# A change to a kernel

A Trainium2 kernel in raw Bass. Each change is traced through the code before it is run; then its result is given, and at the end why.

## The inputs

From the reference program:

~~~python
kernel_name = 'mk_vit_tower_cls_d2_tok_img1024_r4_761f64'
~~~

The reference program's inputs, by name, type and shape:

~~~text
x: float32 [16, 3, 96, 96]
cls_tok: float32 [1, 1, 256]
L0_tok_Wp: float32 [768, 256]
L0_tok_bp: float32 [256]
L0_tok_ln1_g: float32 [768]
L0_tok_ln1_b: float32 [768]
L0_tok_ln2_g: float32 [256]
L0_tok_ln2_b: float32 [256]
L0_attn_Wq: float32 [256, 256]
L0_attn_bq: float32 [256]
L0_attn_Wk: float32 [256, 256]
L0_attn_bk: float32 [256]
L0_attn_Wv: float32 [256, 256]
L0_attn_bv: float32 [256]
L0_attn_Wo: float32 [256, 256]
L0_attn_bo: float32 [256]
L0_ffn_centroids: float32 [8, 256]
L0_ffn_ln_g: float32 [8, 256]
L0_ffn_ln_b: float32 [8, 256]
L0_ffn_w1: float32 [8, 1024, 256]
L0_ffn_b1: float32 [8, 1024]
L0_ffn_w2: float32 [8, 256, 1024]
L0_ffn_b2: float32 [8, 256]
L1_attn_w_q: float32 [256, 256]
L1_attn_w_k: float32 [256, 256]
L1_attn_w_v: float32 [256, 256]
L1_attn_w_o: float32 [256, 256]
L1_ffn_router_w: float32 [256, 8]
L1_ffn_router_b: float32 [8]
L1_ffn_w1: float32 [8, 256, 2048]
L1_ffn_w2: float32 [8, 1024, 256]
~~~

## The kernel

This version passes the check below. Parts that the changes do not touch are left out, as marked.

~~~python
from contextlib import ExitStack
import numpy as np
import concourse.bass as bass
from concourse import mybir
P = 128
IMAGES, CHANNELS, SIDE, PATCH = 16, 3, 96, 16
GRID = SIDE // PATCH
SEQ = GRID * GRID + 1
TOKENS = IMAGES * SEQ
TILES = -(-TOKENS // P)
ROWS = TILES * P
D = 256
DC = D // P
PD = PATCH * PATCH * CHANNELS
PC = PD // P
HEADS, HD = 16, 16
PAIRS = IMAGES // 2
PW = 2 * SEQ
# ... lines 19 to 33 left out
SCALE = HD ** -0.5
# ... lines 35 to 43 left out
def constant_columns():
    p = np.arange(P)[:, None]
    token = np.arange(ROWS).reshape(TILES, P).T
# ... lines 47 to 57 left out
    tables = {
        "ident": np.eye(P),
# ... lines 60 to 66 left out
        "of_image": (image[:, :, None] == np.arange(IMAGES)).reshape(P, -1),
# ... lines 68 to 70 left out
        "first": (valid[:, :, None] * (EXPERTS - np.arange(EXPERTS))).reshape(P, -1),
        "full": np.broadcast_to(WIN * np.arange(1, 1 + SPILLS), (P, SPILLS)),
        "own_window": np.broadcast_to(WIN * own_block - 1, (P, EXPERTS)),
        "to_spill": np.broadcast_to(WIN * (STATIC - own_block), (P, EXPERTS)),
        "last_slot": WIN * LAST_BLOCK + p,
        "upto": np.broadcast_to(np.tril(np.ones((EXPERTS, EXPERTS))).reshape(-1), (P, EXPERTS * EXPERTS)),
        "slot": np.broadcast_to(1 + np.arange(WIN), (P, WIN)),
        "window": np.broadcast_to(np.arange(SPILLS + 2), (P, SPILLS + 2)),
    }
    row_tables = {
        "image_of": (flat // SEQ)[None, :] == np.arange(IMAGES)[:, None],
        "patch_row": np.pad(np.stack([(flat % SEQ == 0), (flat % SEQ != 0)]), ((0, IMAGES - 2), (0, 0))),
    }
    where, at = {}, 0
    for name, table in tables.items():
        where[name] = (at, at + table.shape[1])
        at += table.shape[1]
    join = lambda ts: np.concatenate([np.asarray(t, np.float32) for t in ts.values()], 1)
# ... lines 89 to 95 stand in the diff
            return ctx.enter_context(nc.sbuf_tensor(name, shape, dt))
        def sem(name):
            return ctx.enter_context(nc.semaphore(name))
        slots_in = nc.dram_tensor("slots_in", [SLOTS, D], F32)
        slots_out = nc.dram_tensor("slots_out", [SLOTS, D], F32)
        slot_row = nc.dram_tensor("slot_row", [P, TILES], F32)
        cst = sb("cst", [P, CONST.shape[1]])
        def table(name, rows=P):
            a, b = CONST_AT[name]
            return cst[0:rows, a:b]
        cst_rows = sb("cst_rows", CONST_ROWS.shape)
        image_of, patch_row = cst_rows[:, 0:ROWS], cst_rows[0:2, ROWS:2 * ROWS]
        ident = table("ident")
        identb = sb("identb", [P, P], BF16)
        causal_b = sb("causal_b", [P, 8 * SEQ], BF16)
        earlier_b = sb("earlier_b", [P, P], BF16)
        ones_b = sb("ones_b", [P, P], BF16)
        arena = sb("arena", [P, RING0 * SLOT0])
        late = arena[:, EARLY0 * SLOT0:]
        patches = late[:, 0:TILES * PD].rearrange("p (t d) -> p t d", d=PD)
        wide = late[:, TILES * PD:TILES * PD + IMAGES * D]
        rest = late[:, TILES * PD + IMAGES * D:]
        patchT = wide[:, 0:PC * ROWS].rearrange("p (t c n) -> p t c n", c=PC, n=P)
        vD = wide[0:PW].rearrange("p (i d) -> p i d", d=D)
        wp_s = sb("wp_s", [P, PC, D])
        ln1_s = sb("ln1_s", [P, 2, PC])
        sums_s = sb("sums_s", [2, D])
# ... lines 123 to 126 left out
        bp_s = sb("bp_s", [P, D])
# ... lines 128 to 173 left out
        qr, kr = (patches[:].rearrange("p t d -> p (t d)")[:, i * DC * ROWS:(i + 1) * DC * ROWS].rearrange("p (c n) -> p c n", n=ROWS)
# ... lines 175 to 205 left out
        wpg_s = rest[:, 0:PC * D].rearrange("p (c n) -> p c n", n=D)
# ... lines 207 to 218 left out
        psum = ctx.enter_context(nc.psum_tensor("psum", [P, 8, 512], F32))
        block = None
        S = {}
        def s(name):
            if name not in S:
                S[name] = sem(name)
            return S[name]
        class Chain:
            def __init__(self, eng, name):
                self.eng, self.sem, self.n, self.base = eng, s(name), 0, 0
            def __call__(self, ins):
                ins.then_inc(self.sem, 1)
                self.n += 1
                self.eng.wait_ge(self.sem, self.base + self.n)
            def post(self, ins):
                ins.then_inc(self.sem, 1)
                self.n += 1
                return self.n
            def until(self, ticket):
                self.eng.wait_ge(self.sem, ticket)
            def loop(self, index, per):
                self.start, self.per = self.n, per
                self.base = index * per
            def again(self, offset):
                self.n = self.start + offset
            def end(self, count):
                self.base, self.n = 0, self.start + count
# ... lines 246 to 258 stand in the diff
            sp.dma_start(cst[:, CONST_FIRST:], const[:, CONST_FIRST:]).then_inc(s("in_const"), 16)
            sp.dma_start(cst_rows[:, 0:ROWS], const_rows[:, 0:ROWS]).then_inc(s("in_const"), 16)
            sp.dma_start(wo0_s[:], wo0[:]).then_inc(s("in_attn0"), 16)
            sp.dma_start(bo0_s[:], bo0.rearrange("(a d) -> a d", a=1).to_broadcast([P, D])).then_inc(s("in_attn0"), 16)
            sp.dma_start(cent_s[:], cent[:]).then_inc(s("in_moe0"), 16)
            sp.dma_start(par_s[:, 0:EXPERTS, :], par_0.rearrange("e p n -> p e n")).then_inc(s("in_moe0"), 16)
            sp.dma_start(b2_last, b2_0[EXPERTS - 1:EXPERTS, :].to_broadcast([P, D])).then_inc(s("in_moe0"), 16)
            sp.dma_start(wa1_s[:], wa1[:]).then_inc(s("in_attn1"), 16)
            sp.dma_start(router_s[:], router[:]).then_inc(s("in_moe1"), 16)
            sp.dma_start(routerb_s[:], router_b.rearrange("(a d) -> a d", a=1).to_broadcast([P, EXPERTS])).then_inc(s("in_moe1"), 16)
        def loads_gpsimd(pool):
            pool.dma_start(cst_rows[0:2, ROWS:], const_rows[0:2, ROWS:]).then_inc(s("in_rows"), 16)
            pool.dma_start(cls_s[:], cls_ln2b[:]).then_inc(s("in_rows"), 16)
            for dst, src in ((bp_s, bp), (ln2g_s, ln2_g)):
                pool.dma_start(dst[:], src.rearrange("(a d) -> a d", a=1).to_broadcast([P, D])).then_inc(s("in_rows"), 16)
        def zeros_sync(sp):
            sp.wait_ge(s("zeros"), 1)
            for slots in (slots_in, slots_out):
                sp.dma_start(slots[:, :].rearrange("(w p) d -> p w d", p=P),
                             zero[:].rearrange("p (o d) -> p o d", o=1).to_broadcast([P, SLOTS // P, D])).then_inc(s("slots_zeroed"), 16)
# ... lines 279 to 304 left out
        def rows_scalar(act, layer):
            kind, dst = (1, xd) if layer == 0 else (0, x)
            act.wait_ge(s("shift_ready"), 1 + 2 * layer)
            for i in range(ON_SCALAR):
                nc.scalar.activation(dst[:, i, :], h[:, i, :], ACT.Identity, bias=shift_both[:, kind, i:i + 1],
                                     scale=rstd_both[:, kind, i:i + 1]).then_inc(s("rows_normed"), 1)
        EMBED_STAGES = [("patch", 0), ("weights", 0), ("y", 0), ("h", 0), ("y", 1), ("shift", 0), ("y", 2), ("h", 1), ("y", 3), ("shift", 1),
                        ("h", 2), ("y", 4), ("shift", 2), ("h", 3), ("h", 4), ("x", 3), ("x", 4)]
        EMBED_POWERS = [("patch", 0), ("patch", 1), ("y", 0), ("patch", 2), ("h", 0), ("patch", 3), ("y", 1), ("y", 2), ("patch", 4), ("h", 1),
                        ("y", 3), ("h", 2), ("y", 4), ("h", 3), ("h", 4)]
        POWERS_OF = {"patch": 0, "y": 1, "h": 2}
# ... lines 316 to 318 left out
        def embed_vector(dve, do):
# ... lines 320 to 325 left out
                return sc[:, i % 2, 0, 0:D]
            def mean_of(kind, i):
                return mv3[:, POWERS_OF[kind], i, 0:1]
            def rstd_of(kind, i):
                return rstd3[:, POWERS_OF[kind], i:i + 1]
            def statistics(kind, i, src, groups=1):
                width = src.shape[-1] // groups
                for g in range(groups):
                    counted = do.post(nc.vector.bn_stats(stats[:, i, g, :], src[:, g * width:(g + 1) * width]))
                do.until(counted)
                do(nc.vector.bn_aggr(mv3[:, POWERS_OF[kind], i, :], stats[:, i, 0:groups, :]))
                nc.vector.tensor_scalar(veps3[:, POWERS_OF[kind], i:i + 1], mv3[:, POWERS_OF[kind], i, 1:2], EPS, None,
                                        ALU.add).then_inc(s("veps_ready"), 1)
            def power_done(kind, i):
                dve.wait_ge(s("rstd_ready"), EMBED_POWERS.index((kind, i)) + 1)
            for stage, i in EMBED_STAGES:
                if stage == "patch":
                    dve.wait_ge(s(f"in_patch{i}"), 16)
# ... lines 344 to 358 stand in the diff
                    dve.wait_ge(s("y_ps"), i + 1)
                    nc.vector.scalar_tensor_tensor(out=x[:, i, :], in0=tile_bank(i), scalar=rstd_of("patch", i), in1=bp_s[:],
                                                   op0=ALU.mult, op1=ALU.add).then_inc(s("y_read"), 1)
                    dve.wait_ge(s("y_read"), i + 1)
                    statistics("y", i, x[:, i, :])
                elif stage == "h":
                    power_done("y", i)
                    do(nc.vector.tensor_tensor(rstd_of("y", i), rstd_of("y", i), table("is_patch")[:, i:i + 1], ALU.mult))
                    do(nc.vector.scalar_tensor_tensor(out=centred(i), in0=x[:, i, :], scalar=mean_of("y", i), in1=ln2g_s[:],
                                                      op0=ALU.subtract, op1=ALU.mult))
                    dve.wait_ge(s("cls_ps"), i + 1 + i % 2)
                    nc.vector.scalar_tensor_tensor(out=h[:, i, :], in0=centred(i), scalar=rstd_of("y", i), in1=row_bank(i),
                                                   op0=ALU.mult, op1=ALU.add).then_inc(s("h_made"), 1)
                    dve.wait_ge(s("h_made"), i + 1)
                    statistics("h", i, h[:, i, :])
                elif stage == "shift":
                    power_done("h", i)
                    nc.vector.scalar_tensor_tensor(out=shift3[:, i:i + 1], in0=rstd_of("h", i), scalar=-1.0, in1=mean_of("h", i),
                                                   op0=ALU.mult, op1=ALU.mult).then_inc(s("shift3_ready"), 1)
                else:
                    power_done("h", i)
                    nc.vector.tensor_scalar(x[:, i, :], h[:, i, :], mean_of("h", i), rstd_of("h", i),
                                            ALU.subtract, ALU.mult).then_inc(s("x_normed"), 1)
# ... lines 382 to 395 left out
        def embed_gpsimd(pool):
            pool.wait_ge(s("in_first"), 16)
            measured, varied = 0, 0
            for kind, i in EMBED_POWERS:
                k = POWERS_OF[kind]
                if kind == "patch" and i > 0:
                    varied += 1
                    pool.wait_ge(s("patch_var"), varied)
                    nc.gpsimd.tensor_scalar(veps3[:, k, i:i + 1], patch_var[:, i:i + 1], EPS, None, ALU.add).then_inc(s("pool_own"), 1)
                    pool.wait_ge(s("pool_own"), varied)
                else:
                    measured += 1
                    pool.wait_ge(s("veps_ready"), measured)
                nc.gpsimd.tensor_tensor(rstd3[:, k, i:i + 1], veps3[:, k, i:i + 1], table("minus_half")[:, 0:1],
                                        ALU.pow).then_inc(s("rstd_ready"), 1)
        def two_banks(c):
            b = 2 * (c % 2)
            return psum[:, b:b + 2, :].rearrange("p b n -> p (b n)")[:, 0:ROWS]
# ... lines 414 to 434 stand in the diff
                                     scale=rstd3[:, POWERS_OF["h"], i:i + 1]).then_inc(s("x_scaled"), 1)
        def constants_scalar(act):
            act.wait_ge(s("in_const"), 32)
            nc.scalar.activation(earlier_b[:], table("earlier"), ACT.Copy)
# ... lines 439 to 445 stand in the diff
            else:
                pe.wait_ge(s("x_normed"), i + 1 - EMBED_ON_SCALAR)
            for c in range(DC):
                last = nc.tensor.transpose(bank(turned_bank(i))[:, c * P:(c + 1) * P], x[:, i, c * P:(c + 1) * P], ident)
            last.then_inc(s("turned_ps"), 1)
        def turn_embedded_scalar(act, i):
            act.wait_ge(s("turned_ps"), i + 1)
            nc.scalar.activation(xT[:, :, i * P:(i + 1) * P], bank(turned_bank(i))[:, 0:DC * P].rearrange("p (c n) -> p c n", n=P),
# ... lines 454 to 465 stand in the diff
                    last = nc.tensor.matmul(tile_bank(i), patchT[:, i, c, :], wpg_s[:, c, :], start=(c == 0), stop=(c == PC - 1))
                last.then_inc(s("y_ps"), 1)
            def row_constants(i):
                if i == 0:
                    pe.wait_ge(s("in_rows"), 64)
# ... lines 471 to 493 stand in the diff
            for i in range(EMBED_ON_SCALAR):
                turn_embedded_tensor(pe, i)
        def turn_tensor(pe, i, layer):
            pe.wait_ge(s("h_added"), layer * TILES + i + 1)
            for c in range(DC):
                last = nc.tensor.transpose(psum[:, i, c * P:(c + 1) * P], h[:, i, c * P:(c + 1) * P], ident)
            last.then_inc(s("turned_ps"), 1)
        def turn_scalar(act, dst, turned):
            for i in range(TILES):
                act.wait_ge(s("turned_ps"), turned * TILES + i + 1)
                nc.scalar.activation(dst[:, :, i * P:(i + 1) * P], psum[:, i, 0:DC * P].rearrange("p (c n) -> p c n", n=P),
                                     ACT.Copy).then_inc(s("turned"), 1)
        swapped = patches[:].rearrange("p t d -> p (t d)")[:, 2 * DC * ROWS:2 * DC * ROWS + 4 * HALF].rearrange("p (s n) -> p s n", n=HALF)
        def bank(b, parts=P):
            return psum[0:parts, b, :]
        def keep_warm(pe, b, count):
            for _ in range(count):
                nc.tensor.matmul(bank(b)[:, 0:8 * SEQ], identb[:], causal_b[:], start=True, stop=True)
        def attention(layer):
# ... lines 513 to 521 left out
                return [("qk", g, c, half) for c in range(DC) for g in (Q, K)]
            by_key = [("t", p) for p in range(PAIRS)]
            if layer == 0:
                units = values[0:2] + queries_keys(0) + by_key[0:4] + values[2:4] + by_key[4:8] + queries_keys(1)
            else:
                units = values + queries_keys(0) + by_key + queries_keys(1)
            banks = 6 if layer == 0 else 8
            def read_count(upto, kind):
                return sum(unit[0] == kind for unit in units[:upto + 1])
            def unit_psum(n, parts=P):
                return psum[0:parts, unit_bank(n), :]
            def unit_bank(n):
                return 4 + n - LATE if layer == 0 and n >= LATE else n % banks
            LATE = len(units) - len(queries_keys(1))
            def project_tensor(pe, first=0, end=len(units)):
                for n in range(first, end):
                    unit = units[n]
                    if n >= banks and (layer == 1 or n < LATE + 2):
# ... lines 540 to 548 stand in the diff
                        turn_embedded_tensor(pe, 4)
                    if layer == 0 and n == 10:
                        pe.wait_ge(s("turned"), TILES)
                    if unit[0] == "t":
                        p = unit[1]
                        pe.wait_ge(s("v_read" + L), DC * (p // (PAIRS // 2) + 1))
                        for j in range(2):
                            for c in range(DC):
                                last = nc.tensor.transpose(
                                    unit_psum(n, PW)[:, j * D + c * P:j * D + (c + 1) * P],
                                    vT[:, c, 2 * p + j, :, :].rearrange("p o k -> p (o k)"), ident)
                    else:
                        _, g, c, half = unit
                        for k in range(DC):
                            last = nc.tensor.matmul(unit_psum(n)[:, 0:HALF], weights[:, k, g, c * P:(c + 1) * P],
                                                    src[:, k, half * HALF:(half + 1) * HALF], start=(k == 0), stop=(k == DC - 1))
                    last.then_inc(s("unit" + L), 1)
            def values_twice(c, half):
                return vT[:, c, half * IMAGES // 2:(half + 1) * IMAGES // 2, :, :]
            def twice(tokens):
                return tokens.rearrange("p (i o k) -> p i o k", o=1, k=SEQ).to_broadcast([P, IMAGES // 2, 2, SEQ])
# ... lines 570 to 580 left out
            def rotate_vector(dve, half):
                images = lambda a: a.rearrange("p (i k) -> p i k", k=SEQ)
                over_images = lambda name: table(name).rearrange("p (o k) -> p o k", o=1).to_broadcast([P, IMAGES // 2, SEQ])
# ... lines 584 to 608 left out
            def project_scalar(act):
                for n, unit in enumerate(units):
# ... lines 611 to 623 left out
                    if unit[0] == "t":
# ... lines 625 to 630 left out
                        nc.scalar.activation(vD[:, 2 * p:2 * p + 2, :], unit_psum(n, PW).rearrange("p (j d) -> p j d", d=D),
                                             ACT.Copy).then_inc(s("t_read" + L), 1)
            def scores_psum(buf):
                return psum[:, 2 * buf:2 * buf + 2, 0:8 * SEQ]
            def scores_tensor(pe, p, buf):
# ... lines 636 to 639 left out
                for c in range(DC):
                    columns = slice(c * 4 * SEQ, (c + 1) * 4 * SEQ)
                    for j in range(2):
                        rows = slice(64 * j, 64 * j + QPAD)
                        for r in range(2):
                            if layer == 0:
                                block = slice(64 * r, 64 * r + QPAD)
                                nc.tensor.matmul(bank(2 * buf + r)[rows, columns], identb[block, block], causal_b[block, columns],
                                                 start=True, stop=False)
                            last = nc.tensor.matmul(bank(2 * buf + r)[rows, columns], qW[64 * r:64 * r + 64, buf, c, j, :],
# ... lines 650 to 654 left out
            def turn_probs_tensor(pe, p, buf):
# ... lines 656 to 658 left out
                for g in range(8):
                    last = nc.tensor.transpose(bank(4 + g // 4, PW)[:, (g % 4) * P:(g % 4 + 1) * P],
                                               prob[:, buf, 2 * g:2 * g + 2, :].rearrange("p a k -> p (a k)"), ident)
                last.then_inc(s("pT_ps"), 1)
            def output_tensor(pe, p, buf):
                pe.wait_ge(s("pT_ready"), done + p + 1)
                pe.wait_ge(s("vM_ready"), done + p + 1)
                dst = bank(6 + buf)
                for g in range(8):
                    r, c, hp = g // 4, (g // 2) % 2, g % 2
                    row = 64 * r + 32 * hp
                    for j in range(2):
                        nc.tensor.matmul(dst[row:row + 32, c * PW + j * SEQ:c * PW + (j + 1) * SEQ],
                                         vM[:, buf, j, c * P + row:c * P + row + 32],
                                         pT[:, buf, g, 64 * j:64 * j + SEQ], start=True, stop=True, tile_position=(0, row))
                    last = nc.tensor.matmul(dst[row:row + 32, (DC + c) * PW:(DC + c + 1) * PW], table("head2", PW)[:, 0:2 * HD],
                                            pT[:, buf, g, :].rearrange("p (j q) -> p j q", j=2)[:, :, 0:SEQ],
                                            start=True, stop=True, tile_position=(0, row))
                last.then_inc(s("o_ps"), 1)
            def tensor(pe):
# ... lines 679 to 705 left out
                def finish(i):
# ... lines 707 to 709 left out
                    for c in range(DC):
                        if layer == 0:
                            last = nc.tensor.matmul(tile_bank(i), oT[:, c, i * P:(i + 1) * P], wo0_s[:, c, :], start=(c == 0), stop=(c == DC - 1))
                        else:
                            last = nc.tensor.transpose(tile_bank(i)[:, c * P:(c + 1) * P], oT[:, c, i * P:(i + 1) * P], ident)
# ... lines 715 to 726 left out
            def softmax_vector(dve, p, buf):
# ... lines 728 to 733 left out
                nc.vector.tensor_tensor(heads(sc[:, buf]), heads(scores_psum(buf)),
                                        smax[:, buf].rearrange("p r (n o) -> p r n o", o=1).to_broadcast([P, 2, 8, SEQ]),
                                        ALU.subtract).then_inc(s("sc_read"), 1)
            def output_vector(dve, p, buf):
                dve.wait_ge(s("o_ps"), done + p + 1)
                nc.vector.reciprocal(srec[:], bank(6 + buf)[:, DC * PW:2 * DC * PW]).then_inc(s("srec"), 1)
                dve.wait_ge(s("srec"), done + p + 1)
                dst = oT[:, :, bass.ds(p * PW, PW)]
                raw = bank(6 + buf)[:, 0:DC * PW].rearrange("p (c n) -> p c n", n=PW)
                rec = srec[:].rearrange("p (c n) -> p c n", n=PW)
                if layer == 0:
                    nc.vector.tensor_tensor(dst, raw, rec, ALU.mult).then_inc(s("o_read"), 1)
# ... lines 746 to 772 left out
            def spread_gpsimd(pool, p, buf):
# ... lines 774 to 777 left out
                for c in range(DC):
                    last = nc.gpsimd.tensor_tensor(
                        kM[:, buf, c, :, :, :],
                        kr[:, c, bass.ds(p * PW, PW)].rearrange("p (j o k) -> p j o k", o=1, k=SEQ).to_broadcast([P, 2, 4, SEQ]),
                        table("head4").rearrange("p (o a u) -> p o a u", o=1, u=1).to_broadcast([P, 2, 4, SEQ]), ALU.mult)
# ... lines 783 to 795 left out
            def mask_values_scalar(act, p, buf):
                act.wait_ge(s("o_read"), read + p - 1)
                of_heads = lambda a, odd: a.rearrange("p j (n a d) -> p (j n) a d", a=2, d=HD)[:, :, odd, :]
                for odd in range(2):
                    last = nc.scalar.activation(of_heads(vM[:, buf], odd), of_heads(vD[:, bass.ds(p * 2, 2), :], odd), ACT.Copy,
                                                scale=table("head2", PW)[:, odd * HD:odd * HD + 1])
                last.then_inc(s("vM_ready"), 1)
            def scalar(act):
                def step(p, buf):
# ... lines 805 to 807 left out
                    nc.scalar.activation(prob[:, buf].rearrange("p n k -> p (n k)"), sc[:, buf].rearrange("p r n -> p (r n)"), ACT.Exp,
                                         scale=SCALE if layer == 0 else qk_scale[:, 0:1]).then_inc(s("exp"), 1)
# ... lines 810 to 816 left out
                    nc.scalar.activation(pT[:, buf], psum[0:PW, 4:6, :].rearrange("p b (g n) -> p (b g) n", n=P),
                                         ACT.Copy).then_inc(s("pT_ready"), 1)
# ... lines 819 to 830 left out
        def moe(layer):
            L = f"_m{layer}"
            F1 = FF * (1 + layer)
            w1, w2 = (w1_0, w2_0) if layer == 0 else (w1_1, w2_1)
# ... lines 835 to 858 left out
            def logits_tensor(pe):
                def logits(i):
                    pe.wait_ge(s("turned"), (1 + layer) * TILES + i + 1)
                    for c in range(DC):
                        last = nc.tensor.matmul(bank(7)[:, i * EXPERTS:(i + 1) * EXPERTS], xT[:, c, i * P:(i + 1) * P],
# ... lines 864 to 873 left out
                ranks = bank(5)[:, 0:(TILES + 1) * EXPERTS]
                nc.tensor.matmul(ranks, earlier_b[:], hot[:].rearrange("p t e -> p (t e)"), start=True, stop=False)
                for u in range(TILES):
                    last = nc.tensor.matmul(ranks[:, (u + 1) * EXPERTS:].rearrange("p (t e) -> p t e", e=EXPERTS), ones_b[:],
                                            hot[:, u:u + 1, :].to_broadcast([P, TILES - u, EXPERTS]), start=False, stop=(u == TILES - 1))
                last.then_inc(s("ranks"), 1)
                keep_warm(pe, 4, 4)
            def route_vector(dve, do):
                T8 = [P, TILES, EXPERTS]
                per_expert = lambda a: a.rearrange("p (o e) -> p o e", o=1).to_broadcast(T8)
                per_row = lambda a: a.rearrange("p (t o) -> p t o", o=1).to_broadcast(T8)
# ... lines 885 to 887 left out
                logits = bank(7)[:, 0:TILES * EXPERTS].rearrange("p (t e) -> p t e", e=EXPERTS)
# ... lines 889 to 911 left out
                ranks = bank(5)[:, 0:TILES * EXPERTS].rearrange("p (t e) -> p t e", e=EXPERTS)
# ... lines 913 to 917 left out
                counts = bank(5)[:, TILES * EXPERTS:(TILES + 1) * EXPERTS]
                c5 = cmp[:, 0:EXPERTS * SPILLS].rearrange("p (e t) -> p e t", t=SPILLS)
                placed = do.post(nc.vector.tensor_tensor(mark, rank[:], per_expert(table("own_window")), ALU.add))
                do(nc.vector.tensor_tensor(c5, counts.rearrange("p (e o) -> p e o", o=1).to_broadcast([P, EXPERTS, SPILLS]),
                                           table("full").rearrange("p (o t) -> p o t", o=1).to_broadcast([P, EXPERTS, SPILLS]), ALU.is_gt))
                do(nc.vector.reduce_sum(nwin[:], c5, AX.X))
                c8 = cmp[:, EXPERTS * SPILLS:EXPERTS * (SPILLS + EXPERTS)].rearrange("p (e f) -> p e f", f=EXPERTS)
                do(nc.vector.tensor_tensor(c8, table("upto").rearrange("p (e f) -> p e f", f=EXPERTS),
                                           nwin[:].rearrange("p (o f) -> p o f", o=1).to_broadcast([P, EXPERTS, EXPERTS]), ALU.mult))
# ... lines 927 to 937 left out
            def tables_vector(dve, do):
                cw = cmp[:, 0:(SPILLS + 2) * EXPERTS].rearrange("p (w e) -> p w e", e=EXPERTS)
                do(nc.vector.tensor_tensor(cw, wend[:].rearrange("p (o e) -> p o e", o=1).to_broadcast([P, SPILLS + 2, EXPERTS]),
                                           table("window").rearrange("p (w o) -> p w o", o=1).to_broadcast([P, SPILLS + 2, EXPERTS]), ALU.is_le))
# ... lines 942 to 962 left out
            def route_scalar(act):
                rows_scalar(act, layer)
                if layer == 0:
                    act.wait_ge(s("shift_ready"), 2)
                    for i in range(TILES):
                        nc.scalar.activation(x[:, i, :], h[:, i, :], ACT.Identity, bias=shift_both[:, 0, i:i + 1],
                                             scale=rstd_both[:, 0, i:i + 1]).then_inc(s("skip_normed"), 1)
                act.wait_ge(s("gate_in"), 1 + layer)
                if layer == 0:
                    nc.scalar.activation(gate[:], gate[:], ACT.Exp, scale=-1.0).then_inc(s("gate_exp"), 1)
# ... lines 973 to 1007 left out
            def load_b2(sp, e, b):
                if layer == 0:
                    sp.dma_start(b2_s[:, b, :], b2_0[bass.ds(e, 1), :].to_broadcast([P, D])).then_inc(s(f"b2_in{b}"), 16)
            def weights_sync(sp):
# ... lines 1012 to 1019 left out
                sp.dma_start(slot_of_token, slot_row.rearrange("p t -> (p t)").rearrange("(a n) -> a n", a=1).to_broadcast([P, ROWS])).then_inc(s("row_in"), 16)
# ... lines 1021 to 1032 left out
                def load(w, u, b, slot, spilt):
# ... lines 1034 to 1036 left out
                    if layer == 0:
                        sp.wait_ge(s("hid_ready" + L), (w - 1) * FC)
                        sp.dma_start(par_s[:, EXPERTS if b == 1 else STATIC, :], par_0[bass.ds(e, 1), :, :].rearrange("e p n -> (e p) n")).then_inc(s(f"par_in{b}"), 16)
# ... lines 1040 to 1053 left out
            def turned_rows(b):
                return bank(7 * b)[:, 0:DC * P]
            def expert_tensor(pe):
# ... lines 1057 to 1063 left out
                def turn_rows(b, arrived, taken):
                    pe.wait_ge(s(f"xw_in{b}" + L), arrived)
                    pe.wait_ge(s("xwT_ready" + L), taken)
                    for c in range(DC):
                        last = nc.tensor.transpose(turned_rows(b)[:, c * P:(c + 1) * P], xw[:, b, c * P:(c + 1) * P], ident)
                    last.then_inc(s("xw_used" + L), 1)
                def hidden(rows, slot, hids):
                    w1v = w1_slot(slot).rearrange("p (k f) -> p k f", f=F1)
                    for f in range(FC):
# ... lines 1073 to 1076 left out
                        for part in range(1 + layer):
                            for k in range(DC):
                                last = nc.tensor.matmul(bank(1 + f % 4)[:, part * WIN:(part + 1) * WIN],
# ... lines 1080 to 1082 left out
                def output(into, slot, hids):
                    w2v = w2_slot(slot).rearrange("p (f n) -> p f n", n=D)
                    for f in range(FC):
                        pe.wait_ge(s("hid_ready" + L), hids + f + 1)
                        last = nc.tensor.matmul(bank(into)[:, 0:D], hid[:, f, :], w2v[:, f, :], start=(f == 0), stop=(f == FC - 1))
# ... lines 1088 to 1123 left out
                for i in range(TILES):
                    nc.tensor.matmul(bank(1 + i)[:, 0:D], in_last[:, i * P:(i + 1) * P], zw_last[:], start=True, stop=True).then_inc(s("y_moe"), 1)
            def expert_vector(dve, do):
# ... lines 1127 to 1139 left out
                def gated(b, acts):
                    for f in range(FC):
                        dve.wait_ge(s("act_ready" + L), acts + f + 1)
                        nc.vector.tensor_tensor(hid[:, f, :], bank(1 + f % 4)[:, WIN:2 * WIN], act_a[:, f % 2, :],
                                                ALU.mult).then_inc(s("hid_ready" + L), 1)
                def rows_back(b, done, stored_count, b2_count):
# ... lines 1146 to 1148 left out
                    if layer == 0:
                        dve.wait_ge(s(f"b2_in{b}"), b2_count)
                        nc.vector.tensor_tensor(zw[:, b, :], bank(5 + b)[:, 0:D], b2_s[:, b, :], ALU.add).then_inc(s("z_ready" + L), 1)
                    else:
                        nc.vector.tensor_copy(zw[:, b, :], bank(5 + b)[:, 0:D]).then_inc(s("z_ready" + L), 1)
# ... lines 1154 to 1192 left out
                if layer == 0:
                    dve.wait_ge(s("in_moe0"), 48)
                    nc.vector.tensor_tensor(zw_last[:], bank(0)[:, 0:D], b2_last, ALU.add).then_inc(s("z_last"), 1)
                else:
                    nc.vector.tensor_copy(zw_last[:], bank(0)[:, 0:D]).then_inc(s("z_last"), 1)
                    do.until(add_gathered(TILES - 1))
                return add_gathered
            def expert_scalar(act):
                def window(acts, done, gains):
                    for f in range(FC):
                        act.wait_ge(s("hid_ps" + L), acts + f + 1)
                        src = bank(1 + f % 4)[:, 0:WIN]
# ... lines 1205 to 1233 left out
        def weight_means_vector(dve):
            dve.wait_ge(s("wsum_ps"), 1)
            nc.vector.tensor_copy(wraw[:], bank(7)[:, 484:504]).then_inc(s("wraw"), 1)
        def weight_scales_vector(dve, do):
# ... lines 1238 to 1241 left out
            for a, columns in enumerate((cent_s, router_s)):
                nc.vector.tensor_tensor(columns[:], columns[:], wbar[:, a:a + 1, :].to_broadcast([P, DC, EXPERTS]),
# ... lines 1244 to 1257 left out
        def quant_weights_tensor(pe):
# ... lines 1259 to 1261 left out
            for a, columns in enumerate((cent_s, router_s)):
                for c in range(DC):
                    nc.tensor.matmul(bank(7)[:, 484 + a * EXPERTS:484 + (a + 1) * EXPERTS], table("ones"), columns[:, c, :],
                                     start=(c == 0), stop=(c == DC - 1))
            nc.tensor.matmul(bank(7)[:, 500:504], table("ones"), wsum[:], start=True, stop=True).then_inc(s("wsum_ps"), 1)
        def image_sums(kinds):
            return bank(7)[:, 0:kinds * IMAGES].rearrange("p (a m) -> p a m", m=IMAGES)
        def of_tokens_vector(dve, do, tag, kinds, into):
# ... lines 1270 to 1272 left out
            for a in range(kinds):
                last = do.post(nc.vector.tensor_tensor(picked[:, :, a, :], own, image_sums(kinds)[:, a:a + 1, :].to_broadcast([P, TILES, IMAGES]),
# ... lines 1275 to 1277 left out
        def gains_vector(dve, do, top, scale):
            do(nc.vector.tensor_tensor(amax[:], high[:], scale, ALU.mult))
# ... lines 1280 to 1283 left out
            return nc.vector.scalar_tensor_tensor(out=act_s[:], in0=act_s[:], scalar=top, in1=scale, op0=ALU.mult, op1=ALU.mult)
# ... lines 1285 to 1329 left out
        def out_statistics(dve, do, tiles):
            for i in tiles:
                dve.wait_ge(s("finished_a1"), i + 1)
                counted = do.post(nc.vector.bn_stats(stats[:, i, 0, :], tile_bank(i)))
                if i < 2:
                    do.post(nc.vector.tensor_reduce(high[:, i:i + 1], tile_bank(i), AX.X, ALU.max))
            return counted
        def quant_out_vector(dve, do):
# ... lines 1338 to 1345 left out
            extreme = lambda into, i, op: do.post(nc.vector.tensor_reduce(into[:, i:i + 1], tile_bank(i), AX.X, op))
# ... lines 1347 to 1365 left out
            round_vector(dve, do, "_o1", lambda i: nc.vector.tensor_scalar(z[:, i, :], tile_bank(i), tokstat[:, i, 0:1], act_s[:, i:i + 1],
                                                                          ALU.subtract, ALU.mult))
        def quant_tensor(pe, tag):
# ... lines 1369 to 1373 left out
            for a, values in enumerate(statistics):
                for i in range(TILES):
                    last = nc.tensor.matmul(image_sums(2)[:, a, :], values[:, i:i + 1].to_broadcast([P, P]),
# ... lines 1377 to 1379 left out
            if tag == "_x1":
                pe.wait_ge(s("spread"), 1)
                for i in range(TILES):
                    last = nc.tensor.transpose(two_banks(0)[:, i * P:(i + 1) * P], spread[:, i, :], ident)
                last.then_inc(s("invT_ps"), 1)
            for i in range(TILES):
# ... lines 1386 to 1388 left out
                for c in range(DC):
                    last = nc.tensor.transpose(turned_bf16(i)[:, c * P:(c + 1) * P], xqb[:, i, c * P:(c + 1) * P], identb[:])
# ... lines 1391 to 1393 left out
        def turned_bf16(i):
            return psum[:, 5 + i % 2, :].bitcast(BF16)[:, 0:DC * P]
        def centre_rows_scalar(act):
            for i in range(TILES):
                act.wait_ge(s("row_mean"), i + 1)
                nc.scalar.activation(x[:, i, :], h[:, i, :], ACT.Identity, bias=mv[:, i, 0:1], scale=-1.0).then_inc(s("centred_rows"), 1)
        def quant_scalar(act, tag):
            def scaled(i):
                if tag == "_x1":
                    made = nc.scalar.activation(z[:, i, :], x[:, i, :], ACT.Copy, scale=act_s[:, i:i + 1])
                else:
                    made = nc.scalar.activation(z[:, i, :], tile_bank(i), ACT.Identity, bias=shift_both[:, 0, i:i + 1], scale=act_s[:, i:i + 1])
                made.then_inc(s("scaled" + tag), 1)
            def channel_major(i):
                act.wait_ge(s("xqT_ps" + tag), i + 1)
                nc.scalar.activation(xTb[:, :, i * P:(i + 1) * P], turned_bf16(i).rearrange("p (c n) -> p c n", n=P),
                                     ACT.Copy).then_inc(s("xqT" + tag), 1)
            act.wait_ge(s("gain" + tag), 1)
            scaled(1)
            if tag == "_x1":
                nc.scalar.activation(spread[:], inv_s[:].rearrange("p (t o) -> p t o", o=1).to_broadcast([P, TILES, P]),
                                     ACT.Copy).then_inc(s("spread"), 1)
            scaled(3)
            for i in range(TILES):
                channel_major(i)
                if i == 0 and tag == "_x1":
                    act.wait_ge(s("invT_ps"), 1)
                    nc.scalar.activation(invT[:], two_banks(0), ACT.Copy).then_inc(s("invT_ready"), 1)
# ... lines 1422 to 1475 left out
        def _(pe):
# ... lines 1477 to 1487 left out
            for i in range(TILES):
                pe.wait_ge(s("xqT_o1"), i + 1)
                for c in range(DC):
                    last = nc.tensor.matmul(tile_bank(i), xTb[:, c, i * P:(i + 1) * P], wq1_s[:, c, 3, :], start=(c == 0), stop=(c == DC - 1))
# ... lines 1492 to 1495 left out
        def _(dve):
            do = Chain(dve, "dve_own")
            embed_vector(dve, do)
            def add_projection(i):
                dve.wait_ge(s("finished_a0"), i + 1)
                return nc.vector.tensor_tensor(h[:, i, :], tile_bank(i), h[:, i, :], ALU.add)
# ... lines 1502 to 1507 left out
            def add_expert(i):
                do.until(add_gathered(i))
                dve.wait_ge(s("y_moe"), i + 1)
                return nc.vector.scalar_tensor_tensor(out=h[:, i, :], in0=bank(1 + i)[:, 0:D], scalar=gate[:, i:i + 1], in1=h[:, i, :],
# ... lines 1512 to 1517 left out
            def add_projection1(i):
                dve.wait_ge(s("y_attn1"), i + 1)
                return nc.vector.scalar_tensor_tensor(out=h[:, i, :], in0=tile_bank(i), scalar=rsmall[:, i:i + 1], in1=h[:, i, :],
# ... lines 1521 to 1524 left out
            for i in range(TILES):
                dve.wait_ge(s("y_moe"), TILES + i + 1)
                nc.vector.scalar_tensor_tensor(out=h[:, i, :], in0=bank(1 + i)[:, 0:D], scalar=gate[:, i:i + 1], in1=h[:, i, :],
                                               op0=ALU.mult, op1=ALU.add).then_inc(s("out_ready"), 1)
def kernel(**inputs):
    import concourse.bacc as bacc
    from concourse.bass_utils import run_bass_kernel_spmd
    a = {k: np.asarray(v) for k, v in inputs.items()}
    def rows(w):
        return w.reshape(w.shape[0] // P, P, *w.shape[1:]).swapaxes(0, 1)
    def col(v):
        return v.reshape(-1, P).T
    patches = a["x"].reshape(IMAGES, CHANNELS, GRID, PATCH, GRID, PATCH).transpose(0, 2, 4, 3, 5, 1).reshape(IMAGES, SEQ - 1, PD)
    xp = np.zeros((ROWS, PD), np.float32)
    xp[:TOKENS].reshape(IMAGES, SEQ, PD)[:, 1:] = patches
    wq, wk, wv = a["L0_attn_Wq"], a["L0_attn_Wk"], a["L0_attn_Wv"]
    bq, bk, bv = a["L0_attn_bq"], a["L0_attn_bk"], a["L0_attn_bv"]
    e1 = a["L0_ffn_w1"].transpose(0, 2, 1).reshape(EXPERTS, DC, P, FF).transpose(0, 2, 1, 3)
    e2 = a["L0_ffn_w2"].transpose(0, 2, 1).reshape(EXPERTS, FC, P, D).transpose(0, 2, 1, 3)
    f1 = a["L1_ffn_w1"].reshape(EXPERTS, DC, P, 2 * FF).transpose(0, 2, 1, 3)
    f2 = a["L1_ffn_w2"].reshape(EXPERTS, FC, P, D).transpose(0, 2, 1, 3)
# ... lines 1546 to 1552 stand in the diff
        "bp": a["L0_tok_bp"],
        "ln2_g": a["L0_tok_ln2_g"],
        "const": CONST,
        "const_rows": CONST_ROWS,
        "wa0": np.stack([rows(w.T) for w in (wq, wk, wv)], 2),
        "ba0": np.stack([col(b) for b in (bq, bk, bv)], 1),
        "wo0": rows(a["L0_attn_Wo"].T),
        "bo0": a["L0_attn_bo"],
        "cent": rows(a["L0_ffn_centroids"].T),
        "w1_0": e1.reshape(EXPERTS, P, DC * FF),
        "w2_0": e2.reshape(EXPERTS, P, FC * D),
        "par_0": np.concatenate([by_expert(a["L0_ffn_ln_g"]), by_expert(a["L0_ffn_ln_b"]), by_expert(a["L0_ffn_b1"])], 2),
        "b2_0": a["L0_ffn_b2"],
        "wa1": np.stack([rows(a[f"L1_attn_w_{n}"].T) for n in "qkvo"], 2),
        "router": rows(a["L1_ffn_router_w"]),
        "router_b": a["L1_ffn_router_b"],
        "w1_1": f1.reshape(EXPERTS, P, DC * 2 * FF),
        "w2_1": f2.reshape(EXPERTS, P, FC * D),
# ... lines 1571 to 1578 left out
    vit_tower(nc, *args.values(), out)
    got = run_bass_kernel_spmd(nc, [arrays], core_ids=[0])
    return got.results[0]["out"].reshape(IMAGES, SEQ, D)
~~~

## The check

Each version is built for the chip and then run in the instruction-level simulator with its race detector on. The run must end, and the outputs must be finite and agree with the reference within bounds. A version can fail by a data race, a semaphore race, a deadlock, NaN or inf, wrong values, a read of memory that it has not written, or a refusal by the build. The simulator fills memory that was never written with NaN and refuses most reads of bytes that still belong to an earlier tile.

## Change 1, to the kernel above

~~~diff
--- before.py
+++ after.py
@@ -89,7 +89,7 @@
     return join(tables), join(row_tables), where
 CONST, CONST_ROWS, CONST_AT = constant_columns()
 CONST_FIRST = P + 2 * TILES
-def vit_tower(nc, xp, xpT, cls_ln2b, Wp, ln1, bp, ln2_g, const, const_rows, wa0, ba0, wo0, bo0, cent, w1_0, w2_0, par_0, b2_0,
+def vit_tower(nc, xp, cls_ln2b, Wp, ln1, bp, ln2_g, const, const_rows, wa0, ba0, wo0, bo0, cent, w1_0, w2_0, par_0, b2_0,
               wa1, router, router_b, w1_1, w2_1, out):
     with ExitStack() as ctx:
         def sb(name, shape, dt=F32):
@@ -246,13 +246,11 @@
         for name in ("dve_own", "act_own", "pool_own"):
             s(name)
         def loads(sp):
+            sp.dma_start(cst[:, 0:CONST_FIRST], const[:, 0:CONST_FIRST]).then_inc(s("in_first"), 16)
+            sp.dma_start(patches[:, 0, :], xp[:, 0, :]).then_inc(s("in_patch0"), 16)
             sp.dma_start(wp_s[:], Wp[:]).then_inc(s("in_embed"), 16)
             sp.dma_start(ln1_s[:], ln1[:]).then_inc(s("in_embed"), 16)
-            sp.dma_start(patches[:, 0, :], xp[:, 0, :]).then_inc(s("in_patch0"), 16)
-            sp.dma_start(cst[:, 0:CONST_FIRST], const[:, 0:CONST_FIRST]).then_inc(s("in_first"), 16)
-            sp.dma_start(patchT[:, 0], xpT[:, 0]).then_inc(s("in_turned0"), 16)
             for i in range(1, TILES):
-                sp.dma_start(patchT[:, i], xpT[:, i]).then_inc(s(f"in_patch{i}"), 16)
                 sp.dma_start(patches[:, i, :], xp[:, i, :]).then_inc(s(f"in_patch{i}"), 16)
             sp.dma_start(wa0_s[:], wa0[:]).then_inc(s("in_attn0"), 16)
             sp.dma_start(ba0_s[:], ba0[:]).then_inc(s("in_attn0"), 16)
@@ -344,15 +342,15 @@
                     statistics("patch", i, patches[:, i, :], groups=3)
                 elif stage == "weights":
                     dve.wait_ge(s("sums_ps"), 1)
-                    nc.vector.tensor_copy(sums_s[:], bank(4, 2)[:, 0:D]).then_inc(s("sums"), 1)
+                    nc.vector.tensor_copy(sums_s[:], bank(0, 2)[:, 0:D]).then_inc(s("sums"), 1)
                     dve.wait_ge(s("sums_ps"), 2)
                     for c in range(PC):
                         dve.wait_ge(s("wpg_ready"), c + 1)
-                        nc.vector.scalar_tensor_tensor(out=wpg_s[:, c, :], in0=bank(3)[:, 0:D], scalar=-1.0 / PD, in1=wpg_s[:, c, :],
+                        nc.vector.scalar_tensor_tensor(out=wpg_s[:, c, :], in0=bank(1)[:, 0:D], scalar=-1.0 / PD, in1=wpg_s[:, c, :],
                                                        op0=ALU.mult, op1=ALU.add).then_inc(s("wp_centred"), 1)
                     dve.wait_ge(s("in_rows"), 64)
                     dve.wait_ge(s("sums_ps"), 3)
-                    nc.vector.tensor_tensor(bp_s[:], bank(2)[:, 0:D], bp_s[:], ALU.add).then_inc(s("bias_row"), 1)
+                    nc.vector.tensor_tensor(bp_s[:], bank(5)[:, 0:D], bp_s[:], ALU.add).then_inc(s("bias_row"), 1)
                     dve.wait_ge(s("bias_row"), 1)
                 elif stage == "y":
                     power_done("patch", i)
@@ -414,21 +412,39 @@
         def row_bank(i):
             return psum[:, 5 + (i + 1) // 2, (i + 1) % 2 * D:(i + 1) % 2 * D + D]
         def tile_bank(i):
-            return psum[:, i, 0:D]
+            return psum[:, i % 2, 0:D]
+        TURN = PC // 2
+        def patch_bank(g):
+            return psum[:, 2 + g % 3, 0:TURN * P]
+        def patch_part(g):
+            return patchT[:, g // 2, g % 2 * TURN:(g % 2 + 1) * TURN, :]
         def embed_scalar(act, do):
             junk = prob[:].rearrange("p b n k -> p (b n k)")[:, 0:PD]
-            act.wait_ge(s("in_embed"), 32)
-            for c in range(PC):
-                nc.scalar.activation(wpg_s[:, c, :], wp_s[:, c, :], ACT.Copy, scale=ln1_s[:, 0, c:c + 1]).then_inc(s("wpg_ready"), 1)
-            act.wait_ge(s("in_first"), 16)
-            nc.scalar.activation(identb[:], ident, ACT.Copy)
-            for i in range(1, TILES):
-                act.wait_ge(s(f"in_patch{i}"), 32)
+            def turn_copies(i):
+                for g in (2 * i, 2 * i + 1):
+                    act.wait_ge(s("patchT_ps"), g + 1)
+                    nc.scalar.activation(patch_part(g), patch_bank(g).rearrange("p (c n) -> p c n", n=P), ACT.Copy).then_inc(s("patchT"), 1)
+            def variance(i):
+                act.wait_ge(s(f"in_patch{i}"), 16)
                 do(nc.scalar.activation(junk, patches[:, i, :], ACT.Copy, accum_out=patch_sum[:, i:i + 1]))
                 do(nc.scalar.activation(patch_mean[:, i:i + 1], patch_sum[:, i:i + 1], ACT.Copy, scale=-float(PD) ** -1.5))
                 nc.scalar.activation(junk, patches[:, i, :], ACT.Square, bias=patch_mean[:, i:i + 1], scale=float(PD) ** -0.5,
                                      accum_out=patch_var[:, i:i + 1]).then_inc(s("patch_var"), 1)
                 act.wait_ge(s("patch_var"), i)
+            turn_copies(0)
+            act.wait_ge(s("in_embed"), 32)
+            for c in range(PC):
+                nc.scalar.activation(wpg_s[:, c, :], wp_s[:, c, :], ACT.Copy, scale=ln1_s[:, 0, c:c + 1]).then_inc(s("wpg_ready"), 1)
+            turn_copies(1)
+            variance(1)
+            turn_copies(2)
+            act.wait_ge(s("in_first"), 16)
+            nc.scalar.activation(identb[:], ident, ACT.Copy)
+            turn_copies(3)
+            variance(2)
+            turn_copies(4)
+            variance(3)
+            variance(4)
             for i in range(EMBED_ON_SCALAR):
                 act.wait_ge(s("shift3_ready"), i + 1)
                 nc.scalar.activation(x[:, i, :], h[:, i, :], ACT.Identity, bias=shift3[:, i:i + 1],
@@ -439,7 +455,7 @@
             nc.scalar.activation(ones_b[:], table("ones"), ACT.Copy)
             nc.scalar.activation(causal_b[:], table("causal"), ACT.Copy).then_inc(s("identb_ready"), 1)
         def turned_bank(i):
-            return i if i < 3 else 10 - i
+            return 2 + i if i < 3 else 10 - i
         def turn_embedded_tensor(pe, i):
             if i < EMBED_ON_SCALAR:
                 pe.wait_ge(s("x_scaled"), i + 1)
@@ -454,12 +470,9 @@
                                  ACT.Copy).then_inc(s("turned"), 1)
         def embed_tensor(pe):
             def embed(i):
-                if i == 0:
-                    pe.wait_ge(s("in_turned0"), 16)
-                else:
-                    pe.wait_ge(s(f"in_patch{i}"), 32)
-                if i == 2:
-                    pe.wait_ge(s("bias_row"), 1)
+                pe.wait_ge(s("patchT"), 2 * i + 2)
+                if i >= 2:
+                    pe.wait_ge(s("y_read"), i - 1)
                 for c in range(PC):
                     if i == 0:
                         pe.wait_ge(s("wp_centred"), c + 1)
@@ -471,23 +484,36 @@
                 nc.tensor.matmul(row_bank(i), patch_row[:, i * P:(i + 1) * P], cls_s[:],
                                  start=True, stop=True).then_inc(s("cls_ps"), 1)
             def on_all_partitions(row):
-                nc.tensor.matmul(bank(3 - row)[:, 0:D], ident[0:2, row:row + 1].to_broadcast([2, P]), sums_s[:],
+                nc.tensor.matmul(bank(1 + 4 * row)[:, 0:D], ident[0:2, row:row + 1].to_broadcast([2, P]), sums_s[:],
                                  start=True, stop=True).then_inc(s("sums_ps"), 1)
+            def turn(i):
+                pe.wait_ge(s(f"in_patch{i}"), 16)
+                for g in (2 * i, 2 * i + 1):
+                    if g >= 3:
+                        pe.wait_ge(s("patchT"), g - 2)
+                    for c in range(TURN):
+                        n = g % 2 * TURN + c
+                        last = nc.tensor.transpose(patch_bank(g)[:, c * P:(c + 1) * P], patches[:, i, n * P:(n + 1) * P], ident)
+                    last.then_inc(s("patchT_ps"), 1)
             pe.wait_ge(s("zeros"), 1)
             for _ in range(WARM_MATMULS // 2):
                 nc.tensor.matmul(psum[:, 7, 0:D], zero[:, 0:P], zero[:], start=True, stop=True)
+            pe.wait_ge(s("in_first"), 16)
+            turn(0)
             pe.wait_ge(s("in_embed"), 32)
             for c in range(PC):
-                last = nc.tensor.matmul(bank(4, 2)[:, 0:D], ln1_s[:, :, c], wp_s[:, c, :],
+                last = nc.tensor.matmul(bank(0, 2)[:, 0:D], ln1_s[:, :, c], wp_s[:, c, :],
                                         start=(c == 0), stop=(c == PC - 1))
             last.then_inc(s("sums_ps"), 1)
             row_constants(0)
-            pe.wait_ge(s("in_first"), 16)
             pe.wait_ge(s("sums"), 1)
             on_all_partitions(0)
             on_all_partitions(1)
+            turn(1)
             for i in range(TILES):
                 embed(i)
+                if i + 2 < TILES:
+                    turn(i + 2)
                 if i < 2:
                     row_constants(2 * i + 1)
                     row_constants(2 * i + 2)
@@ -540,9 +566,8 @@
                         kind = units[n - banks][0]
                         pe.wait_ge(s(f"{kind}_read" + L), read_count(n - banks, kind))
                     if layer == 0 and n == 0:
+                        pe.wait_ge(s("y_read"), TILES)
                         pe.wait_ge(s("turned"), 3)
-                    if layer == 0 and n in (3, 4):
-                        pe.wait_ge(s("y_read"), n + 1)
                     if layer == 0 and n == 6:
                         pe.wait_ge(s("h_made"), TILES)
                         turn_embedded_tensor(pe, 3)
@@ -1546,7 +1571,6 @@
     by_expert = lambda v: v.reshape(EXPERTS, -1, P).transpose(0, 2, 1)
     arrays = {
         "xp": rows(xp),
-        "xpT": xp.reshape(TILES, P, PC, P).transpose(3, 0, 2, 1),
         "cls_ln2b": np.stack([a["cls_tok"].reshape(D), a["L0_tok_ln2_b"]]),
         "Wp": rows(a["L0_tok_Wp"]),
         "ln1": np.stack([col(a["L0_tok_ln1_g"]), col(a["L0_tok_ln1_b"])], 1),
~~~

### Trace

1. Hunks in order.
 - Signature and arrays: `xpT` leaves both.
 - `loads`: `in_first` and `in_patch0` come first, `in_turned0` goes, and `in_patch{i}` now totals 16.
 - `embed_vector`: the "weights" stage reads bank 0 for the sums, bank 1 for row 0 and bank 5 for row 1.
 - `tile_bank(i)`: `psum[:, i, 0:D]` becomes `psum[:, i % 2, 0:D]`. `TURN`, `patch_bank` (banks 2 to 4) and `patch_part` are new.
 - `embed_scalar`: patch copies with semaphore `patchT`, and `variance` reordered.
 - `turned_bank`: 2, 3, 4, 7, 6.
 - `embed_tensor`: `turn(i)`, `patchT` and `y_read` waits, and sums in banks 0, 1 and 5.
 - `project_tensor`: `y_read` >= 5 at n == 0, and the waits at n 3 and 4 go.

2. Inputs. The call passes `*args.values()`, and `xpT` leaves the dictionary and the signature at the same place. `patches[:, i, :]` is the only DMA on `in_patch{i}`. DVE waits for 16, ACT `variance` for 16 and PE `turn` for 16. With one DMA per semaphore, 16 is full completion. This closes.

3. Who writes `patchT` before `embed` reads it? `turn(i)` transposes six chunks of 128 columns as g = 2i and 2i+1. Three chunks of 128 fp32 make 1536 bytes, which fits one 2 KiB bank. ACT waits `patchT_ps` >= g+1, copies, and increments `patchT`. `embed(i)` waits `patchT` >= 2i+2: 2 for i = 0, 6 for i = 2, 10 for i = 4. Chunk n lands at `patchT[:, i, n, :]`, as the matmul reads it. The transpose needs `ident`, and PE waits `in_first` >= 16 first.

4. Can a patch bank be overwritten before its copy? Bank 2 + g%3: g = 3 reuses bank 2 of g = 0 after `patchT` >= 1; g = 5 reuses bank 4 of g = 2 after 3; g = 9 reuses bank 2 of g = 6 after 7. The wait `g - 2` matches the reuse distance of three. Closed.

5. Weight banks. Sums go to bank 0, DVE copies them and posts `sums`, and PE waits for it before writing bank 1 and bank 5. `row_constants(0)` writes bank 5 columns 256:512, and its first reader is the later "h" stage, while row 1 uses columns 0:256. `embed(0)` waits `wp_centred` 1 to 6, so DVE has finished with bank 1 before `embed(1)` writes it. DVE reads bank 5 after `sums_ps` 3, and no later embed matmul writes bank 5. Nothing collides here.

6. Embed reuse of banks 0 and 1: `embed(2)` waits `y_read` >= 1, `embed(3)` 2, `embed(4)` 3. Each covers the DVE read two tiles back. Correct in this phase.

7. Does the new order deadlock? ACT runs copies 0, `wpg`, copies 1, variance 1, copies 2, copies 3, variance 2, copies 4, then variances 3 and 4. PE runs turn 0, sums, turn 1, embed 0, turn 2, embed 1, turn 3, embed 2, turn 4. `embed(2)` needs y 0, which needs the patch 0 power only. `embed(3)` needs y 1, which follows h 0 on DVE and needs variance 1. Turn 4 needs only `embed(2)` to be past. Patch 3's power follows copies 4. `embed(4)` needs y 2, fed by variance 2. h 1 needs `cls_ps` 3, issued after `embed(0)`. The chain progresses.

8. Later embedding banks. `turned_bank` 2, 3, 4 follow the `x_scaled` increments of ACT, which come after all its patch copies. Tiles 3 and 4 use banks 7 and 6 after `h_made` 5. Unit 0 writes bank 0 after `y_read` 5, covering banks 0 and 1; its wait on `turned` >= 3 covers banks 2 to 4. The removed waits at n 3 and 4 guarded the old y banks and are subsumed.

9. `tile_bank` is a shared helper, so its other users need the same test. The printed users are `finish`, `add_projection`, `out_statistics`, `quant_out_vector`, `quant_scalar("_o1")`, the layer 1 output matmuls and `add_projection1`. All five tiles used separate banks 0 to 4 before; now tiles 0, 2 and 4 share bank 0, and tiles 1 and 3 share bank 1.

10. Layer 0: `finish(i)` writes `nc.tensor.matmul(tile_bank(i), oT...)`, and DVE reads `tile_bank(i)` after `finished_a0` >= i+1. Is `finish(2)` ordered after the DVE add of tile 0? Lines 707 to 709 and the end of `tensor` are left out, so this place alone is not decided.

11. Layer 1 output projection, printed in full at its core: for each i PE does `pe.wait_ge(s("xqT_o1"), i + 1)` and then two matmuls into `tile_bank(i)`. At i = 2 the wait is `xqT_o1` >= 3, posted by ACT's `channel_major(2)`. That ACT copy depends on PE's transposes and on the rounding of tile 2, not on `add_projection1(0)`. DVE reads bank 0 for tile 0 after `y_attn1` >= 1. No printed wait makes PE's write of bank 0 at i = 2 follow that read. The Trainium skill's PSUM page says that a TensorE write and a VectorE access of one bank × quadrant at once are a collision, and nothing arbitrates them. Here even the bytes are the same.

12. Layer 1 before that: `finish(i)` transposes into `tile_bank(i)`. `out_statistics` waits only `finished_a1` >= i+1, and then `round_vector` and `scaled(1)`, `scaled(3)` read `tile_bank(i)` again after `gain_o1`, which rests on statistics of all five tiles. All five transposes must therefore precede the rounding, and by then tile 0's data in bank 0 has been replaced by tile 4's. A wait between `finish(2)` and the last read of tile 0 would be circular, so the overwrite is unavoidable. `z[:, 0]` would be built from tile 4, which also means wrong values if the run gets that far. The statistics read of tile 0 on DVE also stands against PE's write of tile 2, with only `finished_a1` printed between them.

13. Weighing: the embedding phase is consistently guarded. The shared helper leaves layer 1 (and perhaps layer 0) with PE writing banks 0 and 1 while DVE or ACT may still read an earlier tile. The wrong values follow from the same reuse, but they show only when outputs are compared, while the detector stops at the unordered access. The forecast is a data race on PSUM banks 0 and 1, with wrong values as the second possibility.

Verdict before the run: it fails with a data race (chance of passing: 3 in 100).

### Result

The version failed with a data race.

~~~text
PsumBankConflict: PSUM bank conflict (core 0): PE WRITE(psum) and the earlier DVE READ(psum) both use PSUM bank 0, partitions 0-31, and nothing orders them: the earlier instruction is DVE instruction #127 and engine PE is only synchronized with DVE instructions through #126.
Prior Instruction I-4536 : DVE TensorTensor wait:S[finished_a0]>=1 out=[dt.float32@h_set:[[1280, 128], [1, 256]]] in=[dt.float32@psum_set:[[4096, 128], [1, 256]], dt.float32@h_set:[[1280, 128], [1, 256]]] op=AluOpType.add  update:S[h_added]++1
Current Instruction I-2442 :  PE Matmult wait:S[o_read]>=8 out=[dt.float32@psum_set:[[4096, 128], [1, 256]]] in=[dt.float32@wo0_s_set:[[512, 128], [1, 256]], dt.float32@oT_set+256:[[1280, 128], [1, 128]]] start_tensor_calc=True stop_tensor_calc=False tile_size=(128, 128) tile_position=(0, 0) 
~~~

## Trying a fix

Step 9 found the shared `tile_bank`; step 10 left this place open. PE's I-2442, `oT_set+256`, is `finish(2)` writing bank 0, synchronized only through DVE #126. DVE #127, I-4536, waiting `finished_a0` >= 1, adds tile 0 from it. Later phases need five banks; only the embedding's reuse has `y_read` waits.

~~~diff
--- before.py
+++ after.py
@@ -356,5 +356,5 @@
                     power_done("patch", i)
                     dve.wait_ge(s("y_ps"), i + 1)
-                    nc.vector.scalar_tensor_tensor(out=x[:, i, :], in0=tile_bank(i), scalar=rstd_of("patch", i), in1=bp_s[:],
+                    nc.vector.scalar_tensor_tensor(out=x[:, i, :], in0=embed_bank(i), scalar=rstd_of("patch", i), in1=bp_s[:],
                                                    op0=ALU.mult, op1=ALU.add).then_inc(s("y_read"), 1)
                     dve.wait_ge(s("y_read"), i + 1)
@@ -413,4 +413,6 @@
             return psum[:, 5 + (i + 1) // 2, (i + 1) % 2 * D:(i + 1) % 2 * D + D]
         def tile_bank(i):
+            return psum[:, i, 0:D]
+        def embed_bank(i):
             return psum[:, i % 2, 0:D]
         TURN = PC // 2
@@ -477,5 +479,5 @@
                     if i == 0:
                         pe.wait_ge(s("wp_centred"), c + 1)
-                    last = nc.tensor.matmul(tile_bank(i), patchT[:, i, c, :], wpg_s[:, c, :], start=(c == 0), stop=(c == PC - 1))
+                    last = nc.tensor.matmul(embed_bank(i), patchT[:, i, c, :], wpg_s[:, c, :], start=(c == 0), stop=(c == PC - 1))
                 last.then_inc(s("y_ps"), 1)
             def row_constants(i):
~~~

`tile_bank` again gives banks 0 to 4 to both attention layers and the layer 1 quantisation, as in the passing kernel. The embedding's writer and reader share `embed_bank`, with the `y_read` waits unchanged, and patch transposes still use banks 2 to 4. No semaphore count or space changes. The run had already passed the embedding's accesses without a reported race. The remaining risk is a left-out embedding use of `tile_bank` or a value error hidden until the end. Chance of passing: 94 in 100.

The patched version passed the check.

The run confirms the repair in the simulator; the patched version was not run on a chip. It cures the fault and gives up only the shared banks outside the embedding, whose two-bank reuse stays. The layer 1 users are mended by the same definition, though no run tested them alone. "Later phases need five banks" is too strong for layer 0: there a wait of `finish(2)` for the add of tile 0 would also order the pair.

## Why change 1 failed

The rule that decides the case is the checker's bank rule: accesses of two engines to the same PSUM bank and partitions must be ordered, and here the TensorE write must come after the VectorE read of what the bank held before. The Trainium skill's PSUM page agrees for a chip: a TensorE write and a VectorE read on one bank × quadrant at once raise a collision and return wrong data. On a chip the add of tile 0 could collide with the write of tile 2, or read tile 2's values in place of its own. Before the change, one bank per tile protected these lines without any wait between tiles.

The trace in hindsight. The forecast was right. Step 9 decided it, by testing the other users of `tile_bank`. Step 10 named the reported place but left it open because of left-out lines; the result settles it as unordered. Step 7 is false in "Turn 4 needs only `embed(2)` to be past": g = 8 and 9 also wait for `patchT` >= 6 and 7, and PE waits for `in_patch4` >= 16. It is false too in "needs the patch 0 power only", since y 0 also waits for `y_ps` >= 1; the absence of a cycle still stands. Steps 11 and 12 concern layer 1 and rest partly on left-out lines, among them the rest of `finish` and of `quant_out_vector`; the failing run stopped in layer 0 and did not test them. The patched version has neither layer 1 overlap, since `tile_bank` is one bank per tile again.

To carry over. When a change folds a shared PSUM bank helper onto fewer banks, list every user of the helper and check, for each reuse, that the new TensorE write is ordered after the last VectorE or ScalarE read of the earlier tile, by its own wait or by a chain of others.
